# Batch-boundary waits and the order of scalar-engine work in the attention block, and the source of the final output store in the int8 feed-forward

A Trainium2 kernel in raw Bass, reviewed for correctness before it was run.

## The reference

~~~python
import numpy as np
import jax
import jax.numpy as jnp
def _softmax(x, axis=-1):
    return jax.nn.softmax(x, axis=axis)
def _gelu(x):
    return jax.nn.gelu(x, approximate=True)
def _silu(x):
    return jax.nn.silu(x)
def _sigmoid(x):
    return jax.nn.sigmoid(x)
def _layernorm(x, axis=-1, eps=1e-05):
    m = jnp.mean(x, axis=axis, keepdims=True)
    v = jnp.var(x, axis=axis, keepdims=True)
    return (x - m) / jnp.sqrt(v + eps)
def _scatter_add(tgt, idx, src, axis=0):
    return tgt.at[idx].add(src)
def _segment_sum(src, seg, n):
    return jax.ops.segment_sum(src, seg, n)
kernel_name = 'mk_xattn_ffn_d2_seqx_r8_6c1c96'
def setup_inputs(seed: int=0):
    np.random.seed(seed)
    _w = jnp.asarray
    def _rec_inputs():
        import jax
        import jax.numpy as jnp
        _rk = jax.random.key(seed)
        x = 7.22e-05 + 1 * jax.random.normal(jax.random.fold_in(_rk, 1), (4, 256, 512), jnp.float32)
        _lenS = 256 - jax.random.randint(jax.random.fold_in(_rk, 7), (4,), 0, max(1, 256 // 4) + 1, jnp.int32)
        _lenS2 = 1601 - jax.random.randint(jax.random.fold_in(_rk, 8), (4,), 0, max(1, 1601 // 4) + 1, jnp.int32)
        _ctx_4096P = jax.random.normal(jax.random.fold_in(_rk, 11), (4, 16, 512), jnp.float32)
        _ctx_4096c = jax.random.dirichlet(jax.random.fold_in(_rk, 511), 0.3 * jnp.ones((16,), jnp.float32), (4, 1601))
        _ctx_4096t = jnp.einsum('bsk,bkd->bsd', _ctx_4096c, _ctx_4096P)
        _ctx_4096t = _ctx_4096t * jax.lax.rsqrt(jnp.mean(jnp.square(_ctx_4096t)) + 1e-12) * 0.953939
        ctx_4096 = 2.81802e-05 + 1.00001 * (_ctx_4096t + 0.3 * jax.random.normal(jax.random.fold_in(_rk, 611), (4, 1601, 512), jnp.float32))
        return (x, ctx_4096)
    x, ctx_4096 = _rec_inputs()
    def _L0_xattn_setup():
        import jax, jax.numpy as jnp
        import numpy as np
        HIDDEN = 512
        N_HEADS = 32
        N_KV_HEADS = 8
        HEAD_DIM = HIDDEN // N_HEADS
        N_REP = N_HEADS // N_KV_HEADS
        EPS = 1e-05
        def _rmsnorm(x, w):
            xf = x.astype(jnp.float32)
            var = jnp.mean(xf * xf, axis=-1, keepdims=True)
            return (xf * jax.lax.rsqrt(var + EPS)).astype(x.dtype) * w
        key = jax.random.key(seed)
        ks = jax.random.split(key, 7)
        B, Q, K = (2, 128, 256)
        scale = 0.02
        return {'hidden_states': jax.random.normal(ks[0], (B, Q, HIDDEN), jnp.float32), 'encoder_hidden_states': jax.random.normal(ks[1], (B, K, HIDDEN), jnp.float32), 'wq': jax.random.normal(ks[2], (N_HEADS * HEAD_DIM, HIDDEN), jnp.float32) * scale, 'wk': jax.random.normal(ks[3], (N_KV_HEADS * HEAD_DIM, HIDDEN), jnp.float32) * scale, 'wv': jax.random.normal(ks[4], (N_KV_HEADS * HEAD_DIM, HIDDEN), jnp.float32) * scale, 'wo': jax.random.normal(ks[5], (HIDDEN, N_HEADS * HEAD_DIM), jnp.float32) * scale, 'ln_w': jnp.ones((HIDDEN,), jnp.float32)}
    _L0_xattn_all = _L0_xattn_setup()
    _L0_xattn_in = {k: v for k, v in _L0_xattn_all.items() if k in ('wq', 'wk', 'wv', 'wo', 'ln_w')}
    del _L0_xattn_all
    def _L0_ffn_setup():
        import jax, jax.numpy as jnp
        import numpy as np
        IN_F = 512
        OUT_F = 512
        RANK = 8
        NUM_EXPERTS = 64
        TOP_K = 16
        ROUTER_DIM = 16
        ALPHA = 32
        SCALING = ALPHA / TOP_K
        BOTTLENECK = NUM_EXPERTS * RANK
        key = jax.random.key(seed)
        ks = jax.random.split(key, 5)
        x = jax.random.normal(ks[0], (4, 512, IN_F), dtype=jnp.float32)
        bound_a = float(np.sqrt(6.0 / IN_F))
        A_w = jax.random.uniform(ks[1], (BOTTLENECK, IN_F), jnp.float32, -bound_a, bound_a)
        B_w = jax.random.normal(ks[2], (OUT_F, BOTTLENECK), dtype=jnp.float32) * 0.02
        Wq_w = jax.random.normal(ks[3], (ROUTER_DIM, IN_F), dtype=jnp.float32) * 0.02
        keys = jax.random.normal(ks[4], (NUM_EXPERTS, ROUTER_DIM), dtype=jnp.float32) * 0.01
        return {'x': x, 'A_w': A_w, 'B_w': B_w, 'Wq_w': Wq_w, 'keys': keys}
    _L0_ffn_all = _L0_ffn_setup()
    _L0_ffn_in = {k: v for k, v in _L0_ffn_all.items() if k in ('A_w', 'B_w', 'Wq_w', 'keys')}
    del _L0_ffn_all
    def _L1_xattn_setup():
        import jax, jax.numpy as jnp
        import numpy as np
        B, Q, D = (8, 64, 512)
        CTX = 512
        H, KV, HD = (16, 4, 96)
        G = H // KV
        key = jax.random.key(seed)
        ks = jax.random.split(key, 6)
        s = 0.02
        return {'latents': jax.random.normal(ks[0], (B, Q, D), jnp.float32), 'context': jax.random.normal(ks[1], (B, CTX, D), jnp.float32), 'Wq': jax.random.normal(ks[2], (H * HD, D), jnp.float32) * s, 'Wk': jax.random.normal(ks[3], (KV * HD, D), jnp.float32) * s, 'Wv': jax.random.normal(ks[4], (KV * HD, D), jnp.float32) * s, 'Wo': jax.random.normal(ks[5], (D, H * HD), jnp.float32) * s}
    _L1_xattn_all = _L1_xattn_setup()
    _L1_xattn_in = {k: v for k, v in _L1_xattn_all.items() if k in ('Wq', 'Wk', 'Wv', 'Wo')}
    del _L1_xattn_all
    def _L1_ffn_setup():
        import jax, jax.numpy as jnp
        import numpy as np
        EPS = 1e-06
        QMAX = 127.0
        def _quant_act(x):
            s = jnp.max(jnp.abs(x), axis=-1, keepdims=True) / QMAX
            s = jnp.maximum(s, 1e-08)
            q = jnp.clip(jnp.round(x / s), -QMAX, QMAX)
            return (q, s)
        def _quant_w(W):
            ws = jnp.max(jnp.abs(W), axis=1, keepdims=True) / QMAX
            ws = jnp.maximum(ws, 1e-08)
            Wq = jnp.clip(jnp.round(W / ws), -QMAX, QMAX)
            return (Wq, ws)
        key = jax.random.key(seed)
        k1, k2, k3, k4, k5 = jax.random.split(key, 5)
        B, S, D, I = (4, 256, 512, 1376)
        return {'hidden_states': jax.random.normal(k1, (B, S, D), dtype=jnp.float32), 'rmsnorm_weight': jax.random.uniform(k2, (D,), dtype=jnp.float32), 'Wg': jax.random.normal(k3, (I, D), dtype=jnp.float32) * 0.02, 'Wu': jax.random.normal(k4, (I, D), dtype=jnp.float32) * 0.02, 'Wd': jax.random.normal(k5, (D, I), dtype=jnp.float32) * 0.02}
    _L1_ffn_all = _L1_ffn_setup()
    _L1_ffn_in = {k: v for k, v in _L1_ffn_all.items() if k in ('rmsnorm_weight', 'Wg', 'Wu', 'Wd')}
    del _L1_ffn_all
    return {'x': x, 'ctx_4096': ctx_4096, 'L0_xattn_wq': _L0_xattn_in['wq'], 'L0_xattn_wk': _L0_xattn_in['wk'], 'L0_xattn_wv': _L0_xattn_in['wv'], 'L0_xattn_wo': _L0_xattn_in['wo'], 'L0_xattn_ln_w': _L0_xattn_in['ln_w'], 'L0_ffn_A_w': _L0_ffn_in['A_w'], 'L0_ffn_B_w': _L0_ffn_in['B_w'], 'L0_ffn_Wq_w': _L0_ffn_in['Wq_w'], 'L0_ffn_keys': _L0_ffn_in['keys'], 'L1_xattn_Wq': _L1_xattn_in['Wq'], 'L1_xattn_Wk': _L1_xattn_in['Wk'], 'L1_xattn_Wv': _L1_xattn_in['Wv'], 'L1_xattn_Wo': _L1_xattn_in['Wo'], 'L1_ffn_rmsnorm_weight': _L1_ffn_in['rmsnorm_weight'], 'L1_ffn_Wg': _L1_ffn_in['Wg'], 'L1_ffn_Wu': _L1_ffn_in['Wu'], 'L1_ffn_Wd': _L1_ffn_in['Wd']}
def reference(x, ctx_4096, L0_xattn_wq, L0_xattn_wk, L0_xattn_wv, L0_xattn_wo, L0_xattn_ln_w, L0_ffn_A_w, L0_ffn_B_w, L0_ffn_Wq_w, L0_ffn_keys, L1_xattn_Wq, L1_xattn_Wk, L1_xattn_Wv, L1_xattn_Wo, L1_ffn_rmsnorm_weight, L1_ffn_Wg, L1_ffn_Wu, L1_ffn_Wd):
    import jax
    import jax.numpy as jnp
    def _L0_xattn_ref(hidden_states, encoder_hidden_states, wq, wk, wv, wo, ln_w):
        import jax, jax.numpy as jnp
        import numpy as np
        HIDDEN = 512
        N_HEADS = 32
        N_KV_HEADS = 8
        HEAD_DIM = HIDDEN // N_HEADS
        N_REP = N_HEADS // N_KV_HEADS
        EPS = 1e-05
        def _rmsnorm(x, w):
            xf = x.astype(jnp.float32)
            var = jnp.mean(xf * xf, axis=-1, keepdims=True)
            return (xf * jax.lax.rsqrt(var + EPS)).astype(x.dtype) * w
        B, Qlen, _ = hidden_states.shape
        _, Klen, _ = encoder_hidden_states.shape
        x = _rmsnorm(hidden_states, ln_w)
        q = jnp.einsum('bqd,hd->bqh', x, wq).reshape(B, Qlen, N_HEADS, HEAD_DIM)
        k = jnp.einsum('bkd,hd->bkh', encoder_hidden_states, wk).reshape(B, Klen, N_KV_HEADS, HEAD_DIM)
        v = jnp.einsum('bkd,hd->bkh', encoder_hidden_states, wv).reshape(B, Klen, N_KV_HEADS, HEAD_DIM)
        q = q.transpose(0, 2, 1, 3)
        k = k.transpose(0, 2, 1, 3)
        v = v.transpose(0, 2, 1, 3)
        k = jnp.repeat(k, N_REP, axis=1)
        v = jnp.repeat(v, N_REP, axis=1)
        scores = jnp.einsum('bhqd,bhkd->bhqk', q, k) / np.sqrt(HEAD_DIM).astype(np.float32)
        attn = jax.nn.softmax(scores.astype(jnp.float32), axis=-1).astype(q.dtype)
        out = jnp.einsum('bhqk,bhkd->bhqd', attn, v)
        out = out.transpose(0, 2, 1, 3).reshape(B, Qlen, HIDDEN)
        return jnp.einsum('bqh,dh->bqd', out, wo)
    def _L0_ffn_ref(x, A_w, B_w, Wq_w, keys):
        import jax, jax.numpy as jnp
        import numpy as np
        IN_F = 512
        OUT_F = 512
        RANK = 8
        NUM_EXPERTS = 64
        TOP_K = 16
        ROUTER_DIM = 16
        ALPHA = 32
        SCALING = ALPHA / TOP_K
        BOTTLENECK = NUM_EXPERTS * RANK
        q = jnp.einsum('bsd,rd->bsr', x, Wq_w)
        scores = jnp.einsum('bsr,er->bse', q, keys)
        top_vals, top_idx = jax.lax.top_k(scores, TOP_K)
        top_w = jax.nn.softmax(top_vals, axis=-1)
        gate = jnp.sum(jax.nn.one_hot(top_idx, NUM_EXPERTS, dtype=top_w.dtype) * top_w[..., None], axis=-2)
        z = jnp.einsum('bsd,nd->bsn', x, A_w)
        z = z.reshape(*z.shape[:-1], NUM_EXPERTS, RANK)
        z_gated = (z * gate[..., None]).reshape(*z.shape[:-2], BOTTLENECK)
        out = jnp.einsum('bsn,on->bso', z_gated, B_w) * SCALING
        return out
    def _L1_xattn_ref(latents, context, Wq, Wk, Wv, Wo):
        import jax, jax.numpy as jnp
        import numpy as np
        B, Q, D = (8, 64, 512)
        CTX = 512
        H, KV, HD = (16, 4, 96)
        G = H // KV
        b, q_len, _ = latents.shape
        hidden = jnp.concatenate([context, latents], axis=1)
        s_len = hidden.shape[1]
        q = (latents @ Wq.T).reshape(b, q_len, H, HD)
        k = (hidden @ Wk.T).reshape(b, s_len, KV, HD)
        v = (hidden @ Wv.T).reshape(b, s_len, KV, HD)
        q = q.transpose(0, 2, 1, 3).reshape(b, KV, G, q_len, HD)
        k = k.transpose(0, 2, 1, 3)
        v = v.transpose(0, 2, 1, 3)
        scale = 1.0 / jnp.sqrt(jnp.asarray(HD, q.dtype))
        scores = jnp.einsum('bkgqd,bksd->bkgqs', q, k) * scale
        attn = jax.nn.softmax(scores.astype(jnp.float32), axis=-1).astype(q.dtype)
        out = jnp.einsum('bkgqs,bksd->bkgqd', attn, v)
        out = out.reshape(b, H, q_len, HD).transpose(0, 2, 1, 3).reshape(b, q_len, H * HD)
        return out @ Wo.T
    def _L1_ffn_ref(hidden_states, rmsnorm_weight, Wg, Wu, Wd):
        import jax, jax.numpy as jnp
        import numpy as np
        EPS = 1e-06
        QMAX = 127.0
        def _quant_act(x):
            s = jnp.max(jnp.abs(x), axis=-1, keepdims=True) / QMAX
            s = jnp.maximum(s, 1e-08)
            q = jnp.clip(jnp.round(x / s), -QMAX, QMAX)
            return (q, s)
        def _quant_w(W):
            ws = jnp.max(jnp.abs(W), axis=1, keepdims=True) / QMAX
            ws = jnp.maximum(ws, 1e-08)
            Wq = jnp.clip(jnp.round(W / ws), -QMAX, QMAX)
            return (Wq, ws)
        B, S, D = hidden_states.shape
        x = hidden_states.reshape(B * S, D)
        x = x * jax.lax.rsqrt(jnp.mean(x * x, axis=-1, keepdims=True) + EPS)
        x = x * rmsnorm_weight
        q, s = _quant_act(x)
        Wgq, wsg = _quant_w(Wg)
        Wuq, wsu = _quant_w(Wu)
        gate = jnp.einsum('td,id->ti', q, Wgq) * s * wsg.T
        up = jnp.einsum('td,id->ti', q, Wuq) * s * wsu.T
        h = jax.nn.silu(gate) * up
        q2, s2 = _quant_act(h)
        Wdq, wsd = _quant_w(Wd)
        out = jnp.einsum('ti,di->td', q2, Wdq) * s2 * wsd.T
        return out.reshape(B, S, D)
    x = x + _L0_xattn_ref(_layernorm(x, axis=-1), ctx_4096, L0_xattn_wq, L0_xattn_wk, L0_xattn_wv, L0_xattn_wo, L0_xattn_ln_w)
    x = x + _L0_ffn_ref(_layernorm(x, axis=-1), L0_ffn_A_w, L0_ffn_B_w, L0_ffn_Wq_w, L0_ffn_keys)
    x = x + _L1_xattn_ref(_layernorm(x, axis=-1), ctx_4096, L1_xattn_Wq, L1_xattn_Wk, L1_xattn_Wv, L1_xattn_Wo)
    x = x + _L1_ffn_ref(_layernorm(x, axis=-1), L1_ffn_rmsnorm_weight, L1_ffn_Wg, L1_ffn_Wu, L1_ffn_Wd)
    return x
_drawn_inputs = setup_inputs
def setup_inputs(seed=0):
    import zlib
    import numpy as np
    out = dict(_drawn_inputs(seed))
    spreads = {'L0_xattn_ln_w': (1.0, 0.6)}
    factors = {'L0_xattn_wq': 6.52,
     'L0_xattn_wk': 6.523,
     'L1_xattn_Wq': 5.128,
     'L1_xattn_Wk': 5.109,
     'L1_ffn_rmsnorm_weight': 3.417}
    for name, (base, spread) in spreads.items():
        noise = np.random.default_rng([zlib.crc32(name.encode()), seed]).standard_normal(out[name].shape)
        drawn = base * np.exp(spread * noise) if base else spread * noise
        out[name] = jnp.asarray(drawn.astype(out[name].dtype))
    for name, factor in factors.items():
        out[name] = (out[name] * factor).astype(out[name].dtype)
    return out
~~~

## The kernel before

This version passed the check below.

Parts that the change does not touch are left out, as marked.

~~~python
from contextlib import ExitStack
import numpy as np
import concourse.bass as bass
from concourse import mybir
F32 = mybir.dt.float32
F16 = mybir.dt.float16
ACT = mybir.ActivationFunctionType
ALU = mybir.AluOpType
AX = mybir.AxisListType.X
P = 128
B, QL, D = 4, 256, 512
CTX = 1601
DC = D // P
TOK = B * QL
TT = TOK // P
QT = QL // P
BANK = 512
S_KEY = QL + CTX
LN_EPS = 1e-5
def cdiv(a, b):
    return -(-a // b)
class Layer:
# ... lines 23 to 39 left out
    def rows(self, t):
        return min(P, self.NK - t * P)
def wait(eng, sem, value):
    if not (isinstance(value, int) and value <= 0):
        eng.wait_ge(sem, value)
def chunks(n, step):
    return [(a, min(step, n - a)) for a in range(0, n, step)]
def attention(nc, L, x_sb, ident32, ident16, ctxT, w, ln_w, tag):
    wq, wk, wv, wo = w
    G, R, T, CO, VW, HD = L.G, L.R, L.T, L.CO, L.VW, L.HD
    KCH = chunks(L.NK, BANK)
    NC = len(KCH)
    JOBS = R * QT * NC
    SHIFT = 96
    KR = SHIFT + 2
# ... lines 55 to 63 left out
    NA, ND, NG = sum(by_act), sum(by_dve), len(groups)
    ctx = ExitStack()
    sb = lambda name, shape, dt: ctx.enter_context(nc.sbuf_tensor(f"{tag}_{name}", shape, dt))
    sem = lambda name: ctx.enter_context(nc.semaphore(f"{tag}_{name}"))
    with ctx:
# ... lines 69 to 91 left out
        aT = [aT_flat[:, i * CO * QL:(i + 1) * CO * QL].rearrange("p (c n) -> p c n", c=CO) for i in range(2)]
        lnw = sb("lnw", [P, D], F32) if ln_w is not None else None
        stats = sb("stats", [P, QT, 6], F32)
        mv = sb("mv", [P, QT, 2], F32)
        var = sb("var", [P, QT], F32)
        std = sb("std", [P, QT], F32)
        rstd = sb("rstd", [P, QT], F32)
        mpart = sb("mpart", [P, R * QT, NC], F32)
# ... lines 100 to 102 left out
        psum = ctx.enter_context(nc.psum_tensor(f"{tag}_ps", [P, 8, BANK], F32))
# ... lines 104 to 110 left out
        s_lo = sem("lo")
        s_var = sem("var_ready")
        s_std = sem("std_ready")
        s_xn = sem("xn_ready")
        s_pg = sem("product")
        s_ga = sem("act_took")
        s_gd = sem("dve_took")
        s_kq = sem("kq_placed")
        s_vg = sem("v_placed")
# ... lines 120 to 139 left out
        NW = len(witems)
# ... lines 141 to 154 left out
        @block.sync
        def _(sp):
            if lnw is not None:
                sp.dma_start(lnw[:, :], ln_w.partition_broadcast(P)).then_inc(s_lnw, 16)
            for i, (src, _, _, _, m, width) in enumerate(witems):
                wait(sp, s_lo, i - 1)
                sp.dma_start(stage_of(i, m, width), src).then_inc(s_w[i % 2], 16)
            with sp.Fori(0, B) as b:
                for c in range(DC):
                    sp.wait_ge(s_lo, NW + b * DC + c - 1)
                    sp.dma_start(stage[:, c % 2, :], ctxT[b, c * P:(c + 1) * P, :]).then_inc(s_w[c % 2], 16)
                if L.stacked:
                    last_k = max(i for i, (k, _) in enumerate(groups) if k in "KQ")
                    sp.wait_ge(s_gd, b * ND + sum(by_dve[:last_k + 1]))
                    sp.wait_ge(s_ga, b * NA + sum(by_act[:last_k + 1]))
                    for s, (kp, qp) in enumerate(((0, 0), (0, 1), (1, 0))):
                        for g in range(G):
                            sp.dma_start(k_tile[s * HD:(s + 1) * HD, 0, g, :],
                                         k_flat[g * HD:(g + 1) * HD, kp, :]).then_inc(s_kq, 16)
                        for h in range(L.heads_per_tile):
                            dst = q_tile[s * HD:(s + 1) * HD, 0, :, :].rearrange(
                                "p (m a) (r q) -> p m a r q", m=L.NQ, r=R)[:, :, h // R, h % R, :]
                            sp.dma_start(dst, q_flat[h * HD:(h + 1) * HD, qp, :, :]).then_inc(s_kq, 16)
        NKQ = 16 * 3 * (G + L.heads_per_tile) if L.stacked else 0
        NCONST = 5 if L.stacked else 2
        @block.gpsimd
        def _(pool):
            n = 0
            if L.stacked:
                for tile in (k_tile[:, 0, :, :], q_tile[:, 0, :, :], v_all[:, :, :, :]):
                    pool.memset(tile, 0.0).then_inc(s_const, 1)
                    n += 1
                    pool.wait_ge(s_const, n)
            pool.memset(k_tile[SHIFT:KR, 0, :, :], 1.0).then_inc(s_const, 1)
            pool.wait_ge(s_const, n + 1)
            pool.memset(v_all[:, :, :, HD:HD + 1], 1.0).then_inc(s_const, 1)
            if L.stacked:
                last_v = NG - len(second)
                def copy(b, g, par, used):
                    pool.wait_ge(s_ga, b * NA + sum(by_act[:last_v]))
                    if used:
                        pool.wait_ge(s_pv, b * (G * T) + (g - 1) * T)
                    pool.tensor_copy(v_g[:, par, :, :], v_all[:, :, g, :]).then_inc(s_vg, 1)
                copy(0, 0, 0, False)
                copy(0, 1, 1, False)
                with pool.Fori(1, G // 2) as i:
                    copy(0, 2 * i, 0, True)
                    copy(0, 2 * i + 1, 1, True)
                with pool.Fori(1, B) as b:
                    with pool.Fori(0, G // 2) as i:
                        copy(b, 2 * i, 0, True)
                        copy(b, 2 * i + 1, 1, True)
        @block.scalar
        def _(act):
            for i, (_, hi, _, scale, m, width) in enumerate(witems):
                act.wait_ge(s_w[i % 2], 16 * (i // 2 + 1))
                act.activation(hi, stage_of(i, m, width), ACT.Copy, scale=scale).then_inc(s_hi, 1)
            act.wait_ge(s_const, NCONST)
            with act.Fori(0, B) as b:
                wait(act, s_pg, b * NG)
                for c in range(DC):
                    act.wait_ge(s_w[c % 2], 16 * (NW // 2 + c // 2 + 1) + b * (16 * (DC // 2)))
                    act.activation(hT[:, 0, c, QL:S_KEY], stage[:, c % 2, :], ACT.Copy).then_inc(s_hi, 1)
                nroot = 2 if lnw is not None else 1
                for k in range(nroot):
                    act.wait_ge(s_var, b * nroot + k + 1)
                    act.activation(std[:, :], var[:, :], ACT.Sqrt).then_inc(s_std, 1)
                def take(i):
                    kind, at = groups[i]
                    bank = psum[:, i % 8, :]
                    act.wait_ge(s_pg, b * NG + i + 1)
                    if kind == "T":
                        act.activation(hT[:, 0, :, at * P:(at + 1) * P],
                                       bank.rearrange("p (c n) -> p c n", c=DC), ACT.Copy).then_inc(s_ga, 1)
                    elif kind == "K":
                        m, n = at
                        a, ln = KCH[n]
                        dst = k_flat[:, 0, a:a + ln] if L.stacked else k_tile[0:HD, 0, m, a:a + ln]
                        act.activation(dst, bank[0:L.MQ, 0:ln], ACT.Copy, scale=1.0 / L.sk).then_inc(s_ga, 1)
                    elif kind == "Q":
                        if L.stacked:
                            dst = q_flat[:, 0, qper * at:qper * at + qper, :]
                        else:
                            dst = q_tile[0:HD, 0, :, :].rearrange("p g (r q) -> p (g r) q", q=QL)[
                                :, qper * at:qper * at + qper, :]
                        act.activation(dst, bank[0:L.MQ, :].rearrange("p (h q) -> p h q", q=QL),
                                       ACT.Copy, scale=1.0 / L.sq).then_inc(s_ga, 1)
                    elif kind == "V":
                        n = L.rows(at)
                        act.activation(v_all[0:n, at, :, 0:HD],
                                       bank[0:n, 0:L.KV].rearrange("p (g d) -> p g d", g=G),
                                       ACT.Copy, scale=1.0 / L.sv).then_inc(s_ga, 1)
                    elif kind == "A":
                        j, n = at
                        act.activation(aT[0][:, 4 * n:4 * n + 4, j * P:(j + 1) * P],
                                       bank.rearrange("p (c n) -> p c n", c=4), ACT.Copy).then_inc(s_ga, 1)
# ... lines 251 to 257 left out
                def phase(g, par, more, start):
                    for t in range(T):
# ... lines 260 to 262 left out
                        act.wait_ge(s_st, e + 1)
                        if not (start and t < 2):
                            act.wait_ge(s_pv, e - 1)
                        act.activation(p_buf[0:n, buf, :], st[buf][0:n, :, :].rearrange("p a n -> p (a n)"),
# ... lines 267 to 270 left out
                run_phases(act, phase)
                for i in range(len(first), NG):
                    if by_act[i]:
                        take(i)
        rms = lnw is not None
        STEPS = 2 * QT + 1 + (2 * QT + 1 if rms else 0) + G * 3
        @block.vector
        def _(dve):
# ... lines 279 to 284 left out
            with dve.Fori(0, B) as b:
# ... lines 286 to 291 left out
                for j in range(QT):
                    after(dve.bn_stats(stats[:, j, :], x_sb[:, b * QT + j, :]))
                dve.drain()
                for j in range(QT):
                    after(dve.bn_aggr(mv[:, j, :], stats[:, j, :]))
                settle()
                dve.tensor_scalar(var[:, :], mv[:, :, 1], LN_EPS, None, ALU.add).then_inc(s_var, 1)
                nroot = 2 if rms else 1
                for c in range(DC):
                    dve.wait_ge(s_hi, NW + b * DC + c + 1)
                    dve.tensor_tensor(hT[:, 1, c, QL:S_KEY], stage[:, c % 2, :], hT[:, 0, c, QL:S_KEY],
                                      ALU.subtract).then_inc(s_lo, 1)
                dve.wait_ge(s_std, b * nroot + 1)
                after(dve.reciprocal(rstd[:, :], std[:, :]))
                settle()
                for j in range(QT):
                    ins = dve.tensor_scalar(xn[:, j, :], x_sb[:, b * QT + j, :], mv[:, j, 0:1], rstd[:, j:j + 1],
                                            ALU.subtract, ALU.mult)
                    if rms:
# ... lines 311 to 313 left out
                if rms:
                    settle()
                    for j in range(QT):
                        after(dve.tensor_tensor_reduce(p_buf[:, j, 0:D], xn[:, j, :], xn[:, j, :], 1.0, 0.0,
                                                       ALU.mult, ALU.add, std[:, j:j + 1]))
                    settle()
                    dve.tensor_scalar(var[:, :], std[:, :], 1.0 / D, 1e-5, ALU.mult, ALU.add).then_inc(s_var, 1)
                    dve.wait_ge(s_std, b * nroot + 2)
                    after(dve.reciprocal(rstd[:, :], std[:, :]))
                    settle()
                    for j in range(QT):
                        dve.scalar_tensor_tensor(xn[:, j, :], xn[:, j, :], rstd[:, j:j + 1], lnw[:, :],
                                                 ALU.mult, ALU.mult).then_inc(s_xn, 1)
                def take(i):
                    kind, at = groups[i]
                    bank = psum[:, i % 8, :]
                    if kind == "O":
                        dve.wait_ge(s_pg, b * NG + i + 1)
                        dve.scalar_tensor_tensor(x_sb[:, b * QT + at, :], bank, 1.0 / L.so,
                                                 x_sb[:, b * QT + at, :], ALU.mult, ALU.add).then_inc(s_gd, 1)
                        return
                    dve.wait_ge(s_ga, b * NA + sum(by_act[:i + 1]))
# ... lines 336 to 353 left out
                    else:
                        j, n = at
                        src, scale = bank.rearrange("p (c n) -> p c n", c=4), 1.0
                        hi, lo = (aT[s][:, 4 * n:4 * n + 4, j * P:(j + 1) * P] for s in range(2))
                    dve.scalar_tensor_tensor(lo, src, scale, hi, ALU.mult, ALU.subtract).then_inc(s_gd, 1)
                for i in range(len(first)):
                    if by_dve[i]:
# ... lines 361 to 377 left out
                def norm(g, base, k):
                    dve.wait_ge(s_tr, b * G + g + 1)
                    if L.stacked:
# ... lines 381 to 383 left out
                        dve.wait_ge(s_step, base + k + 1)
                        dst = attn[:, :, bass.ds(g * (R * HD), R * HD)].rearrange("p j (r d) -> p j r d", r=R)
                        dve.tensor_tensor(dst, o[:, :, :, 0:HD], r4.to_broadcast([P, QT, R, HD]),
                                          ALU.mult).then_inc(s_norm, 1)
# ... lines 388 to 399 left out
                def take_oT(g):
# ... lines 401 to 403 left out
                    else:
                        dst, src = scratch[0:VW, :], oT[0:VW, :, :].rearrange("p a n -> p (a n)")
                    if not (isinstance(g, int) and g == 0):
                        dve.wait_ge(s_tr, b * G + g)
                    dve.tensor_copy(dst, src).then_inc(s_otc, 1)
# ... lines 409 to 411 left out
                def phase(g, par, more, start):
                    here = own + 2 + g * 3 - (0 if start else 1)
                    k = 0
                    if not start:
                        norm(g - 1, here, 0)
                        k = 1
# ... lines 418 to 422 left out
                norm(G - 1, own + 2 + (G - 1) * 3, 0)
                for i in range(len(first), NG):
                    if by_dve[i]:
                        take(i)
        NORMS = 1 if L.stacked else 2
        @block.tensor
        def _(pe):
            pe.wait_ge(s_const, NCONST)
            with pe.Fori(0, B) as b:
                def product(i):
                    kind, at = groups[i]
                    bank = psum[:, i % 8, :]
                    if i >= 8:
                        if by_dve[i - 8]:
                            pe.wait_ge(s_gd, b * ND + sum(by_dve[:i - 7]))
                        else:
                            pe.wait_ge(s_ga, b * NA + sum(by_act[:i - 7]))
# ... lines 440 to 443 left out
                    elif kind in "KQV":
                        if groups[i - 1][0] == "T":
                            pe.wait_ge(s_lo, NW + b * DC + DC)
                            pe.wait_ge(s_gd, b * ND + QT)
                        ops = []
                        for c in range(DC):
# ... lines 450 to 455 left out
                                ins = pe.matmul(bank[0:L.MQ, 0:ln], wkT[:, wp, c, m * L.MQ:(m + 1) * L.MQ],
                                                hT[:, xp, c, L.K0 + a:L.K0 + a + ln],
                                                start=o == 0, stop=o == len(ops) - 1)
                        elif kind == "Q":
                            for u in range(qper):
                                m = at * qper + u
                                for o, (c, wp, xp) in enumerate(ops):
                                    ins = pe.matmul(bank[0:L.MQ, u * QL:(u + 1) * QL],
                                                    wqT[:, wp, c, m * L.MQ:(m + 1) * L.MQ],
                                                    hT[:, xp, c, 0:QL], start=o == 0, stop=o == len(ops) - 1)
                        else:
                            n = L.rows(at)
                            for o, (c, wp, xp) in enumerate(ops):
                                ins = pe.matmul(bank[0:n, 0:L.KV], hT[:, xp, c, L.K0 + at * P:L.K0 + at * P + n],
                                                wvT[:, wp, c, :], start=o == 0, stop=o == len(ops) - 1)
                    elif kind == "A":
                        j, n = at
                        for c in range(4):
                            s = (4 * n + c) * P
                            ins = pe.transpose(bank[:, c * P:(c + 1) * P], attn[:, j, s:s + P], ident32)
                    else:
                        if at == 0:
                            pe.wait_ge(s_gd, b * ND + sum(by_dve[:NG - QT]))
                        o = 0
                        for c in range(CO):
                            for wp, xp in ((0, 0), (0, 1), (1, 0)):
                                ins = pe.matmul(bank, aT[xp][:, c, at * P:(at + 1) * P], woT[:, wp, c, :],
                                                start=o == 0, stop=o == 3 * CO - 1)
                                o += 1
                    ins.then_inc(s_pg, 1)
                wait(pe, s_gd, b * ND)
                for i in range(len(first)):
                    product(i)
                pe.wait_ge(s_ga, b * NA + sum(by_act[:len(first)]))
                pe.wait_ge(s_gd, b * ND + sum(by_dve[:len(first)]))
                if L.stacked:
                    pe.wait_ge(s_kq, (b + 1) * NKQ)
                def max_job(g, k, head):
                    m, n = divmod(k, NC)
                    a, ln = KCH[n]
                    done = b * (G * JOBS) + g * JOBS + k
                    if k >= 2:
                        pe.wait_ge(s_red, done - 1)
                    elif head == 1:
                        pe.wait_ge(s_shc, b * G + g)
                    elif head >= 2:
                        pe.wait_ge(s_norm, (b * G + g - 1) * NORMS)
                    pe.matmul(mx[:, k % 2, 0:ln], q_tile[0:SHIFT, 0, g, m * P:(m + 1) * P],
                              k_tile[0:SHIFT, 0, g, a:a + ln], start=True, stop=True).then_inc(s_mx, 1)
                def turn_shift(g):
                    pe.wait_ge(s_m, b * G + g + 1)
                    for m in range(R * QT):
                        ins = pe.matmul(mx[SHIFT:KR, m // 4, (m % 4) * P:(m % 4 + 1) * P], mm[:, m, :], ident16,
                                        start=True, stop=True, tile_position=(0, SHIFT))
                    ins.then_inc(s_sh, 1)
                def score_T(g, t, par, start):
                    e = b * (G * T) + g * T + t
                    n = L.rows(t)
                    if not (start and t < 2):
                        pe.wait_ge(s_exp, e - 1)
                    if t == 0:
# ... lines 517 to 558 left out
                def phase(g, par, more, start):
                    score_T(g, 0, par, start)
                    done = 0
                    for t in range(T):
                        if t + 1 < T:
                            score_T(g, t + 1, par, start)
                        if t == 0 and not start:
                            turn_o(g - 1)
                        if more:
# ... lines 568 to 576 left out
                pe.wait_ge(s_norm, (b + 1) * G * NORMS)
                for i in range(len(first), NG):
                    product(i)
def routed_ffn(nc, x_sb, ident32, wA, wB, wR, keysT, tag):
    E, RANK, RD, SCALING = 64, 8, 16, 2.0
    NB = E * RANK
    SW = 64.0
    NEG = -3.0e38
    ctx = ExitStack()
    sb = lambda name, shape, dt: ctx.enter_context(nc.sbuf_tensor(f"{tag}_{name}", shape, dt))
    sem = lambda name: ctx.enter_context(nc.semaphore(f"{tag}_{name}"))
    with ctx:
# ... lines 589 to 611 left out
        psum = ctx.enter_context(nc.psum_tensor(f"{tag}_ps", [P, 6, BANK], F32))
# ... lines 613 to 622 left out
        @block.sync
        def _(sp):
            for dst, src in ((wa32, wA), (wb32, wB), (wr32, wR)):
                sp.dma_start(dst[:, :, :], src.rearrange("(c p) n -> p c n", p=P)).then_inc(s_in, 16)
            sp.dma_start(keys[:, :], keysT).then_inc(s_in, 16)
        @block.scalar
        def _(act):
# ... lines 630 to 632 left out
            with act.Fori(0, TT) as i:
                act.wait_ge(s_var, i + 1)
                act.activation(small[:, 1:2], small[:, 0:1], ACT.Sqrt).then_inc(s_std, 1)
                act.wait_ge(s_xT, i + 1)
                act.activation(xT[:, 0, :, :], p_xT.rearrange("p (c n) -> p c n", c=DC), ACT.Copy).then_inc(s_xhi, 1)
# ... lines 638 to 644 left out
        STEPS = 7
        @block.vector
        def _(dve):
# ... lines 648 to 651 left out
            with dve.Fori(0, TT) as i:
# ... lines 653 to 659 left out
                step(dve.bn_aggr(mv[:, :], stats[:, :]))
                dve.tensor_scalar(small[:, 0:1], mv[:, 1:2], LN_EPS, None, ALU.add).then_inc(s_var, 1)
                dve.wait_ge(s_std, i + 1)
                step(dve.reciprocal(small[:, 2:3], small[:, 1:2]))
                dve.tensor_scalar(xn[:, :], x_sb[:, i, :], mv[:, 0:1], small[:, 2:3], ALU.subtract,
# ... lines 665 to 671 left out
                step(dve.max(top[:, 0, :], sc[:, :]))
                dve.tensor_scalar(small[:, 3:4], top[:, 0, 0:1], -1.0, None, ALU.mult).then_inc(s_nmax, 1)
                dve.match_replace(w1[:, :], top[:, 0, :], sc[:, :], NEG)
                dve.drain()
                dve.max(top[:, 1, :], w1[:, :])
                dve.drain()
                step(dve.match_replace(w2[:, :], top[:, 1, :], w1[:, :], NEG))
                step(dve.tensor_scalar(mask[:, :], w2[:, :], NEG, None, ALU.is_equal))
                dve.wait_ge(s_ex, i + 1)
                step(dve.tensor_tensor_reduce(gm[:, :], ex[:, :], mask[:, :], 1.0, 0.0, ALU.mult, ALU.add,
                                              small[:, 4:5]))
                step(dve.reciprocal(small[:, 5:6], small[:, 4:5]))
# ... lines 684 to 693 left out
                dve.wait_ge(s_y, i + 1)
                dve.scalar_tensor_tensor(x_sb[:, i, :], p_y, 1.0 / SW, x_sb[:, i, :], ALU.mult,
                                         ALU.add).then_inc(s_x, 1)
                assert count[0] == STEPS
        @block.tensor
# ... lines 699 to 725 left out
def int8_ffn(nc, x_sb, ident32, ident16, norm_w, Wg, Wu, Wd, out, tag):
    I = Wg.shape[0]
    IT = cdiv(I, P)
    ICH = chunks(I, BANK)
    QMAX, FLOOR, EPS = 127.0, 1e-8, 1e-6
    ROUND = 1.5 * 2.0 ** 23
    ctx = ExitStack()
    sb = lambda name, shape, dt: ctx.enter_context(nc.sbuf_tensor(f"{tag}_{name}", shape, dt))
    sem = lambda name: ctx.enter_context(nc.semaphore(f"{tag}_{name}"))
    with ctx:
# ... lines 736 to 745 left out
        NI = len(items)
# ... lines 747 to 757 left out
        gl = sb("gl", [P, I], F32)
        ul = sb("ul", [P, I], F32)
        hq = sb("hq", [P, I], F16)
        hqT = sb("hqT", [P, IT, P], F16)
        res = sb("res", [P, D], F32)
        stats = sb("stats", [P, 6], F32)
        mv = sb("mv", [P, 2], F32)
        sm = sb("sm", [P, 12], F32)
        pbig = ctx.enter_context(nc.psum_tensor(f"{tag}_pb", [P, 6, BANK], F32))
        ptr = ctx.enter_context(nc.psum_tensor(f"{tag}_pt", [P, 1024], F16))
        py = ctx.enter_context(nc.psum_tensor(f"{tag}_py", [P, BANK], F32))
        s_raw = [sem("raw0"), sem("raw1")]
        s_nw, s_out = sem("nw"), sem("out")
        s_wq, s_wt, s_wc, s_wr, s_wb, s_step = sem("wq"), sem("wt"), sem("wc"), sem("wr"), sem("wb"), sem("step")
        s_ones = sem("ones")
        s_var, s_std, s_xq, s_xT, s_xTc = sem("var"), sem("std"), sem("xq"), sem("xT"), sem("xTc")
        s_gu, s_gl, s_sl, s_hq, s_hT, s_hTc, s_y, s_x = (sem(n) for n in ("gu", "gl", "sl", "hq", "hT", "hTc", "y", "x"))
        batches = []
        for n, it in enumerate(items):
            for a, m in chunks(cdiv(it[5], P), 8):
                batches.append((n, a, m))
        block = ctx.enter_context(nc.Block())
        @block.sync
        def _(sp):
            sp.dma_start(nw[:, :], norm_w.partition_broadcast(P)).then_inc(s_nw, 16)
            for n, (src, _, _, a, m, width) in enumerate(items):
                wait(sp, s_wq, n - 1)
                sp.dma_start(raw[0:m, n % 2, 0:width], src).then_inc(s_raw[n % 2], 16)
            with sp.Fori(0, TT) as i:
                sp.wait_ge(s_x, i + 1)
                sp.dma_start(out[bass.ds(i * P, P), :], res[:, :]).then_inc(s_out, 16)
            sp.wait_ge(s_out, 16 * TT)
        @block.gpsimd
        def _(pool):
            pool.memset(ones[:, :], 1.0).then_inc(s_ones, 1)
        @block.scalar
        def _(act):
            for k, (n, a, m) in enumerate(batches):
                _, dst, _, col, rows, width = items[n]
                act.wait_ge(s_wt, k + 1)
                full = m if (a + m) * P <= width else m - 1
                src = ptr[:, 0:m * P].rearrange("p (c n) -> p c n", c=m)
                last = None
                if full:
                    last = act.activation(dst[:, a:a + full, col:col + rows], src[:, 0:full, 0:rows], ACT.Copy)
                if full < m:
                    if last is not None:
                        last.then_inc(s_wc, 1)
                    part = width - (a + full) * P
                    last = act.activation(dst[0:part, a + full, col:col + rows], src[0:part, full, 0:rows], ACT.Copy)
                last.then_inc(s_wc, 1)
            with act.Fori(0, TT) as i:
                for k in range(2):
                    act.wait_ge(s_var, 2 * i + k + 1)
                    act.activation(sm[:, 1:2], sm[:, 0:1], ACT.Sqrt).then_inc(s_std, 1)
                act.wait_ge(s_xT, i + 1)
                act.activation(xqT[:, :, :], ptr[:, 0:DC * P].rearrange("p (c n) -> p c n", c=DC),
                               ACT.Copy).then_inc(s_xTc, 1)
                act.wait_ge(s_gl, i + 1)
                act.activation(gl[:, :], gl[:, :], ACT.Silu, scale=sm[:, 4:5]).then_inc(s_sl, 1)
                for k, (a, m) in enumerate(chunks(IT, 8)):
# ... lines 819 to 825 left out
        WSTEPS = 5
        XSTEPS = 19
        @block.vector
        def _(dve):
            def quantise(step, rows, width, src, scale, inverse, tmp, dst):
# ... lines 831 to 833 left out
                step(dve.tensor_scalar(tmp, src, inverse, QMAX, ALU.mult, ALU.min))
                step(dve.tensor_scalar(tmp, tmp, -QMAX, ROUND, ALU.max, ALU.add))
                return dve.tensor_scalar(dst, tmp, ROUND, None, ALU.subtract)
            dve.wait_ge(s_ones, 1)
            for n, (_, _, row, a, m, width) in enumerate(items):
# ... lines 839 to 846 left out
                quantise(wstep, m, width, raw[0:m, n % 2, 0:width], wsc[0:m, 0:1], wsc[0:m, 1:2],
                         work[0:m, 0:width], quant[0:m, n % 2, 0:width]).then_inc(s_wq, 1)
                wait(dve, s_wr, n)
                dve.tensor_scalar(wcol[0:m, :], ones[0:m, :], wsc[0:m, 0:1], None, ALU.mult).then_inc(s_wb, 1)
                dve.wait_ge(s_wr, n + 1)
                dve.tensor_copy(row[:, a:a + m], py[:, 0:m]).then_inc(s_wb, 1)
# ... lines 853 to 855 left out
            dve.wait_ge(s_nw, 16)
            with dve.Fori(0, TT) as i:
                count = [0]
                def step(ins):
                    count[0] += 1
                    ins.then_inc(s_step, 1)
                    dve.wait_ge(s_step, NI * WSTEPS + i * XSTEPS + count[0])
                dve.bn_stats(stats[:, :], x_sb[:, i, :])
                dve.drain()
                step(dve.bn_aggr(mv[:, :], stats[:, :]))
                dve.tensor_scalar(sm[:, 0:1], mv[:, 1:2], LN_EPS, None, ALU.add).then_inc(s_var, 1)
                dve.wait_ge(s_std, 2 * i + 1)
                step(dve.reciprocal(sm[:, 2:3], sm[:, 1:2]))
                step(dve.tensor_scalar(xn[:, :], x_sb[:, i, :], mv[:, 0:1], sm[:, 2:3], ALU.subtract, ALU.mult))
                step(dve.tensor_tensor_reduce(xr[:, :], xn[:, :], xn[:, :], 1.0, 0.0, ALU.mult, ALU.add, sm[:, 3:4]))
                dve.tensor_scalar(sm[:, 0:1], sm[:, 3:4], 1.0 / D, EPS, ALU.mult, ALU.add).then_inc(s_var, 1)
                dve.wait_ge(s_std, 2 * i + 2)
                step(dve.reciprocal(sm[:, 2:3], sm[:, 1:2]))
                step(dve.scalar_tensor_tensor(xr[:, :], xn[:, :], sm[:, 2:3], nw[:, :], ALU.mult, ALU.mult))
                quantise(step, P, D, xr[:, :], sm[:, 4:5], sm[:, 5:6], xn[:, :], xq[:, :]).then_inc(s_xq, 1)
                dve.wait_ge(s_gu, 2 * i + 1)
                dve.tensor_tensor(gl[:, :], pbig[:, 0:3, :].rearrange("p a n -> p (a n)")[:, 0:I], wsg[:, :],
                                  ALU.mult).then_inc(s_gl, 1)
                dve.wait_ge(s_gu, 2 * i + 2)
                step(dve.tensor_tensor(ul[:, :], pbig[:, 3:6, :].rearrange("p a n -> p (a n)")[:, 0:I], wsu[:, :],
                                       ALU.mult))
                dve.wait_ge(s_sl, i + 1)
                step(dve.scalar_tensor_tensor(ul[:, :], ul[:, :], sm[:, 4:5], gl[:, :], ALU.mult, ALU.mult))
                quantise(step, P, I, ul[:, :], sm[:, 6:7], sm[:, 7:8], work[:, :], hq[:, :]).then_inc(s_hq, 1)
                dve.wait_ge(s_y, i + 1)
                wait(dve, s_out, 16 * i)
                step(dve.scalar_tensor_tensor(res[:, :], py[:, :], sm[:, 6:7], wsd[:, :], ALU.mult, ALU.mult))
                dve.tensor_tensor(res[:, :], res[:, :], x_sb[:, i, :], ALU.add).then_inc(s_x, 1)
                assert count[0] == XSTEPS, count[0]
        @block.tensor
        def _(pe):
            taken = 0
            k = 0
            for n, (_, dst, row, col, rows, width) in enumerate(items):
                pe.wait_ge(s_wq, n + 1)
                for a, m in chunks(cdiv(width, P), 8):
                    wait(pe, s_wc, taken)
                    for c in range(m):
                        w = min(P, width - (a + c) * P)
                        ins = pe.transpose(ptr[0:w, c * P:c * P + rows],
                                           quant[0:rows, n % 2, (a + c) * P:(a + c) * P + w], ident16[0:rows, 0:rows])
                    ins.then_inc(s_wt, 1)
                    full = m if (a + m) * P <= width else m - 1
                    taken += (1 if full else 0) + (1 if full < m else 0)
                    k += 1
                pe.wait_ge(s_wb, 2 * n + 1)
                pe.matmul(py[:, 0:rows], wcol[0:rows, :], ident32[0:rows, 0:rows], start=True,
                          stop=True).then_inc(s_wr, 1)
            pe.wait_ge(s_wc, taken)
            pe.wait_ge(s_wb, 2 * NI)
            with pe.Fori(0, TT) as i:
                pe.wait_ge(s_xq, i + 1)
                for c in range(DC):
                    ins = pe.transpose(ptr[:, c * P:(c + 1) * P], xq[:, c * P:(c + 1) * P], ident16)
                ins.then_inc(s_xT, 1)
                pe.wait_ge(s_xTc, i + 1)
                for half, w in enumerate((wgT, wuT)):
                    for n, (a, m) in enumerate(ICH):
# ... lines 919 to 935 left out
def build(nc, a, out, upto=4, start=0):
    with ExitStack() as ctx:
        sb = lambda name, shape, dt: ctx.enter_context(nc.sbuf_tensor(name, shape, dt))
        x_sb = sb("x_sb", [P, TT, D], F32)
        id32 = sb("id32", [P, P], F32)
        id16 = sb("id16", [P, P], F16)
        s_x = ctx.enter_context(nc.semaphore("x_in"))
        s_id = ctx.enter_context(nc.semaphore("ident"))
        with nc.Block() as block:
            @block.sync
            def _(sp):
                sp.dma_start(x_sb[:, :, :], a["x"].rearrange("(t p) n -> p t n", p=P)).then_inc(s_x, 16)
                sp.wait_ge(s_x, 16)
            @block.gpsimd
            def _(pool):
# ... lines 951 to 959 left out
        if upto >= 1 > start:
            attention(nc, L0, x_sb, ident32, ident16, a["ctxT"], (a["wq0"], a["wk0"], a["wv0"], a["wo0"]),
                      a["ln_w"], "a0")
        if upto >= 2 > start:
            routed_ffn(nc, x_sb, ident32, a["wA"], a["wB"], a["wR"], a["keysT"], "f0")
        if upto >= 3 > start:
            attention(nc, L1, x_sb, ident32, ident16, a["ctxT"], (a["wq1"], a["wk1"], a["wv1"], a["wo1"]), None, "a1")
        if upto >= 4 > start:
            int8_ffn(nc, x_sb, ident32, ident16, a["norm_w"], a["Wg"], a["Wu"], a["Wd"], out, "f1")
        else:
            s_dbg = ctx.enter_context(nc.semaphore("dbg"))
            with nc.Block() as block:
                @block.sync
                def _(sp):
                    sp.dma_start(out.rearrange("(t p) n -> p t n", p=P), x_sb[:, :, :]).then_inc(s_dbg, 16)
                    sp.wait_ge(s_dbg, 16)
def lay_out(x, ctx_4096, L0_xattn_wq, L0_xattn_wk, L0_xattn_wv, L0_xattn_wo, L0_xattn_ln_w, L0_ffn_A_w, L0_ffn_B_w,
            L0_ffn_Wq_w, L0_ffn_keys, L1_xattn_Wq, L1_xattn_Wk, L1_xattn_Wv, L1_xattn_Wo, L1_ffn_rmsnorm_weight,
# ... lines 978 to 988 left out
def kernel(**inputs):
# ... lines 990 to 993 left out
    aps = {k: nc.dram_tensor(f"in_{k}", v.shape, mybir.dt.from_np(v.dtype), kind="ExternalInput").ap()
           for k, v in arrays.items()}
    out = nc.dram_tensor("out", (TOK, D), F32, kind="ExternalOutput").ap()
# ... lines 997 to 1000 left out
~~~

## The change

The change trims synchronisation at the batch boundary of the attention loop and at the end of the int8 feed-forward. The scalar engine takes the layernorm square root first and then converts the context tiles. It relies on `s_var` instead of a separate wait for the previous batch's products, and the tensor engine drops its own batch-start wait on `s_gd`. In the last layer the residual sum is written back into `x_sb` and stored from there, so the vector engine no longer waits for the previous store before it reuses `res`.

~~~diff
--- before.py
+++ after.py
@@ -210,15 +210,16 @@
                 act.wait_ge(s_w[i % 2], 16 * (i // 2 + 1))
                 act.activation(hi, stage_of(i, m, width), ACT.Copy, scale=scale).then_inc(s_hi, 1)
             act.wait_ge(s_const, NCONST)
             with act.Fori(0, B) as b:
-                wait(act, s_pg, b * NG)
+                nroot = 2 if lnw is not None else 1
+                act.wait_ge(s_var, b * nroot + 1)
+                act.activation(std[:, :], var[:, :], ACT.Sqrt).then_inc(s_std, 1)
                 for c in range(DC):
                     act.wait_ge(s_w[c % 2], 16 * (NW // 2 + c // 2 + 1) + b * (16 * (DC // 2)))
                     act.activation(hT[:, 0, c, QL:S_KEY], stage[:, c % 2, :], ACT.Copy).then_inc(s_hi, 1)
-                nroot = 2 if lnw is not None else 1
-                for k in range(nroot):
-                    act.wait_ge(s_var, b * nroot + k + 1)
+                if nroot == 2:
+                    act.wait_ge(s_var, b * nroot + 2)
                     act.activation(std[:, :], var[:, :], ACT.Sqrt).then_inc(s_std, 1)
                 def take(i):
                     kind, at = groups[i]
                     bank = psum[:, i % 8, :]
@@ -482,9 +483,8 @@
                                 ins = pe.matmul(bank, aT[xp][:, c, at * P:(at + 1) * P], woT[:, wp, c, :],
                                                 start=o == 0, stop=o == 3 * CO - 1)
                                 o += 1
                     ins.then_inc(s_pg, 1)
-                wait(pe, s_gd, b * ND)
                 for i in range(len(first)):
                     product(i)
                 pe.wait_ge(s_ga, b * NA + sum(by_act[:len(first)]))
                 pe.wait_ge(s_gd, b * ND + sum(by_dve[:len(first)]))
@@ -784,9 +784,9 @@
                 wait(sp, s_wq, n - 1)
                 sp.dma_start(raw[0:m, n % 2, 0:width], src).then_inc(s_raw[n % 2], 16)
             with sp.Fori(0, TT) as i:
                 sp.wait_ge(s_x, i + 1)
-                sp.dma_start(out[bass.ds(i * P, P), :], res[:, :]).then_inc(s_out, 16)
+                sp.dma_start(out[bass.ds(i * P, P), :], x_sb[:, i, :]).then_inc(s_out, 16)
             sp.wait_ge(s_out, 16 * TT)
         @block.gpsimd
         def _(pool):
             pool.memset(ones[:, :], 1.0).then_inc(s_ones, 1)
@@ -882,11 +882,10 @@
                 dve.wait_ge(s_sl, i + 1)
                 step(dve.scalar_tensor_tensor(ul[:, :], ul[:, :], sm[:, 4:5], gl[:, :], ALU.mult, ALU.mult))
                 quantise(step, P, I, ul[:, :], sm[:, 6:7], sm[:, 7:8], work[:, :], hq[:, :]).then_inc(s_hq, 1)
                 dve.wait_ge(s_y, i + 1)
-                wait(dve, s_out, 16 * i)
                 step(dve.scalar_tensor_tensor(res[:, :], py[:, :], sm[:, 6:7], wsd[:, :], ALU.mult, ALU.mult))
-                dve.tensor_tensor(res[:, :], res[:, :], x_sb[:, i, :], ALU.add).then_inc(s_x, 1)
+                dve.tensor_tensor(x_sb[:, i, :], res[:, :], x_sb[:, i, :], ALU.add).then_inc(s_x, 1)
                 assert count[0] == XSTEPS, count[0]
         @block.tensor
         def _(pe):
             taken = 0
~~~

## The check

The check is the build for the chip, then a run in the instruction-level simulator with its race detector on. The run must end, and the outputs must be finite and agree with the reference within bounds. The ways it can end:

A. it passes
B. a data race: two accesses to the same memory (SBUF, PSUM or DRAM) that nothing orders, a PSUM bank conflict among them
C. a semaphore race: a wait that different increments can meet, or an increment or clear that is not ordered with a wait and can change what the wait sees
D. deadlock or hang: instructions wait on each other for ever, whether the build finds the cycle, the simulator stops, or the run times out
E. NaN or inf turns up in an output or on the way
F. wrong values: finite, but they differ from the reference by more than the check allows
G. a read of memory that was never written or still holds another tile's data, or an access out of bounds
H. the build refuses the kernel: no space, an operand or instruction that the hardware rules do not allow, or a check of the builder such as low-precision accumulation
I. the chip stops the program with an error

## The review, before the run

**PSUM bank 0 across batches (least trusted).** `product(i)` waits for a bank's last reader only when `i >= 8`, so the removed `wait(pe, s_gd, b * ND)` was the explicit guard for the first banks of a new batch. Rebuilding `groups` from the shapes gives 25 for layer 0 (2 T, 4 K, 2 Q, 13 V, 2 A, 2 O). Layer 1 has 49 (2, 16, 8, 15, 6, 2). In both, the last O product sits in bank 0 and is read by the vector engine's `scalar_tensor_tensor(x_sb..., bank, ...)`. The next batch's first T transpose writes the same bank, so the hazard is real.

The remaining order runs through `s_xn`. The T branch is not shown, but it must wait for `xn`, and its four hidden lines fit a wait plus the transposes. `xn` of batch b is produced on the vector engine after the O takes of batch b-1. Between them stands `dve.drain()` after `bn_stats`, which completes the O reads even if program order alone is not trusted. The passing version already relies on drain for `stats`. From the first K product on, `pe.wait_ge(s_gd, b * ND + QT)` covers every older `s_gd` increment. The A reads were closed earlier by the wait at `if at == 0`.

**`hT` context columns.** The scalar engine overwrites `hT[:, 0, c, QL:S_KEY]`, which K and V products of batch b-1 read. The old guard was `wait(act, s_pg, b * NG)`. The new one is `act.wait_ge(s_var, b * nroot + 1)`. The vector engine raises that count only after its last O take, which waited for `s_pg` at `(b-1)*NG + NG`. All products of the old batch are therefore finished. The old vector subtract that read these columns is ordered by the same chain, and again by `s_lo`, the stage DMA and `s_w`.

**Deadlock and counts.** The vector engine increments `s_var` before its first `s_hi` wait, so the scalar engine's earlier wait is satisfiable. It then gives `s_std`, four `s_hi`, and, when `nroot == 2`, waits for `b*2 + 2`. The vector engine reaches that point after taking `s_std >= b*2 + 1` and all four `s_hi`. Per batch there are 2 (layer 0) or 1 (layer 1) increments of `s_var` and `s_std`, as before.

**`var` and `std`.** Each `var` rewrite follows a wait on `s_std`. Each scalar write of `std` follows an `s_var` raised after the vector engine settled its reads. Moving the first square root ahead of the copies adds no overlap.

**`res` and `x_sb` in the int8 layer.** Without the `s_out` wait, `res` is rewritten in trip i+1 while trip i's add may still read it. That trip's `bn_stats` and `dve.drain()` come between, followed by many stepped instructions. The RAW from `res` into the add is still covered by `step`. The add is elementwise in place on one slice. The store waits for `s_x >= i + 1`, raised by that add. No later instruction writes slice i, so the store can stay in flight.

**Stores and `s_out`.** Up to 8 stores may now be in flight together, writing disjoint rows of `out` and reading disjoint slices. The only wait left is the total, `16 * TT`, which no partial set can meet. The shared semaphore is therefore safe.

**Store source.** `x_sb[:, i, :]` now gives the DMA a register-held SBUF offset. The partition stays in dim 0 and the row is 512 contiguous fp32. The Trainium skill's DMA page says a DGE table carries an SBUF base entry, which supports such an address. No other visible DMA in this kernel uses one, so a small build risk remains.

**Numerics.** The same operations run on the same operands; only the sum's destination changes.

Chances: A 0.85, B 0.06, C 0.01, D 0.02, E 0.005, F 0.01, G 0.01, H 0.03, I 0.005.

Forecast: A

## The result

The version passed the check.

## Which parts matter

Each of these was run through the same check:

- the change without its part at lines 788 to 788 (from `sp.dma_start(out[bass.ds(i * P, P), :], res[:, :]).then_inc(s_out, 16)`) of the kernel before: failed with a data race ("RaceCondition: Single-core race (core 0) / WRITE(f1_res) without proper synchronization with prior op READ(f1_res) that updates f1_out to 16, but this WRITE only waited on f1_out >= 0. The prior op is SDMA packets on HWDGE queue of SP (qSPDynamicHW) engines 0,1,2,3,4,5,6,7,8,9,10,11,12,13,14,15 (#273 on engine 0). / Prior Instruction I-7287 :  SP DMACopy out=[dt.float32@out_set:R[SP_tmp_7285][[512, 128], [1, 512]], R64[SP_bcreg1_lo:SP_bcreg1_hi]] in=[dt.float32@f1_res_set:[[512, 128], [1, 512]], R64[SP_bcreg1_lo:SP_bcreg1_hi]] queue=qSPDynamicHW mode=Cop")
- the change without its part at lines 886 to 888 (from `wait(dve, s_out, 16 * i)`) of the kernel before: gave wrong values ("output 0 (4, 256, 512): relative error 2.827e-01 (under 2e-2 is asked for); farthest at (3, 168, 359): 1.6877784729003906 for -0.17576861381530762")

## Why

**Int8 layer: two edits that need each other.** Before the change, each trip's add wrote `res`, the store read `res`, and `wait(dve, s_out, 16 * i)` kept the next trip from overwriting `res` while that store was in flight. The new version drops that wait, so the store must stop reading `res`. It now reads `x_sb[:, i, :]`, a slice that one trip alone writes. `sp.wait_ge(s_x, i + 1)` orders the store after the add that increments `s_x`, and no later instruction in the loop writes slice i.

Both single-part runs confirm this.

- With the old store kept, the detector reported `WRITE(f1_res) without proper synchronization with prior op READ(f1_res)`, the write having `only waited on f1_out >= 0`. The removed wait had been the only order between the store and the next write of `res`.
- With the old add and wait kept, the store sends `x_sb` without the feed-forward term. Nothing races, because that slice is stable. The run ended with wrong values, relative error 2.827e-01.

`res` is still rewritten every trip, but its only reader is now the vector engine's add. The next trip's `bn_stats` and `dve.drain()` stand between that read and the next write. The product itself is wrapped in `step`, so the add sees it complete.

Up to eight stores now share `s_out`. The only remaining wait is `sp.wait_ge(s_out, 16 * TT)`, that is 128, the full total, so no partial set of completions can meet it.

**PSUM bank 0 at the batch boundary.** With 25 groups in layer 0 and 49 in layer 1, the last O product uses index 24 or 48, both bank 0. The next batch's first transpose writes that bank, and the bank-reuse wait in `product` applies only `if i >= 8`. The removed `wait(pe, s_gd, b * ND)` stood there.

What remains is a chain. The vector engine finishes its O takes, runs `bn_stats`, then `dve.drain()`, and only then produces `xn` and raises `s_xn`. The transpose needs `xn`; its own wait lies in left-out lines. From the first K product on, `pe.wait_ge(s_gd, b * ND + QT)` covers all older takes explicitly. If the next batch's normalisation were moved ahead of the O takes on the vector engine, the transposes could overwrite bank 0 under the reader (not run).

**Context columns of `hT`.** The scalar engine rewrites them after `act.wait_ge(s_var, b * nroot + 1)`. The vector engine raises that count after its last O take, which had waited for `s_pg` to reach the end of the old batch.

For the reads by K and V products there is a second cover. At the end of each batch the scalar engine takes the A groups after `act.wait_ge(s_pg, b * NG + i + 1)`. Those groups come after every K and V product. The `s_var` wait is therefore probably not the only order for those reads.

**Square root order.** In each batch the first `s_var` increment precedes the vector engine's waits on `s_hi` for the context tiles, so the scalar engine's earlier wait can be met. In layer 0 the second root waits for `b * nroot + 2`, which the vector engine raises after the four `s_hi` and the first `s_std`. Increments per batch still match waits: two in layer 0, one in layer 1.

**Not settled.** No run shown leaves out an attention part alone. The pass shows those edits are jointly acceptable, but not which edge carries each hazard. No time was measured.

## On a chip

The order of the O read and the next transpose in bank 0 rests on the vector engine's `dve.drain()` and the `s_xn` chain, as read from the code, part of it in left-out lines. The Trainium skill's page "PSUM — Partial Sum Buffer" says an overlap of two engines in one bank and quadrant is a hardware error with wrong data, and that a drain waits for the engine to go idle. Nothing shown runs this version on a chip or measures whether the removed waits save time.

## The review in hindsight

The forecast of A was right. The deciding step was to treat each removed wait as a real hazard and find what else ordered the pair. It computed that the last O product shares bank 0 with the next first transpose, and named `dve.drain()` and `s_xn` as the remaining order. For the store it noted that "No later instruction writes slice i, so the store can stay in flight", which is the property that the run with the old store lacks.

It marked the attention boundary as the place least trusted. The only failing runs shown are in the int8 layer, but no run shown leaves out an attention part alone, so this ranking is not refuted.

One small gap: for `hT` it gave the `s_var` chain as the replacement and missed that the scalar engine's own A takes already wait past every K and V product.

The build doubt about a register-held SBUF source is closed by the pass. The race message does not bear on it: the offset register `R[SP_tmp_7285]` stands in the `out` operand, and the `R64` pair is printed alike in both operands.

## What to carry to other kernels

When a wait that protects a staging buffer is removed, check that the in-flight reader has moved to memory nobody rewrites, and that writer and store moved together. Here one half alone raced, and the other half alone stored a stable buffer that lacked the last addition, which only the comparison of values caught. When several stores in flight share one semaphore, check that every wait on it asks for the full total of their increments, because an intermediate value does not tell which data has landed (the Trainium skill, "DMA: Bandwidth & Descriptors").
